# A change to a kernel

A Trainium2 kernel in raw Bass. Each change is traced through the code before it is run; then its result is given, and at the end why.

## The inputs

From the reference program:

~~~python
kernel_name = 'mk_decoder_postln_d1_seqx_r4_689a29'
~~~

The reference program's inputs, by name, type and shape:

~~~text
x: float32 [8, 256, 512]
fside_S2_0: float32 [256]
ctx_2048: float32 [8, 256, 512]
L0_attn_q1_w: float32 [512, 512]
L0_attn_k1_w: float32 [512, 512]
L0_attn_q2_w: float32 [512, 512]
L0_attn_k2_w: float32 [512, 512]
L0_attn_v_w: float32 [512, 512]
L0_attn_o_w: float32 [512, 512]
L0_attn_lambda_param: float32 [16]
L0_xattn_k: float32 [32, 512]
L0_ffn_w1: float32 [1365, 512]
L0_ffn_w3: float32 [1365, 512]
L0_ffn_w2: float32 [512, 1365]
~~~

## The kernel

This version passes the check below. Parts that the changes do not touch are left out, as marked.

~~~python
from contextlib import ExitStack
import numpy as np
import concourse.bass as bass
from concourse import mybir
F32 = mybir.dt.float32
F16 = mybir.dt.float16
I32 = mybir.dt.int32
ALU = mybir.AluOpType
ACT = mybir.ActivationFunctionType
AX = mybir.AxisListType.X
RMAX = bass.bass_isa.ReduceOp.max
RADD = bass.bass_isa.ReduceOp.add
ds = bass.ds
P = 128
B, S, D = 8, 256, 512
# ... lines 16 to 30 left out
CX, CQ1, CK1, CK, CLAM, CX1, CQ2, CK2, CV, CO = range(10)
W_COL = (CQ1, CK1, CQ2, CK2, CV, CO)
NMAX = 10
def wait(eng, sem, value):
    if not (isinstance(value, int) and value <= 0):
        eng.wait_ge(sem, value)
def wait_alone(eng, sem, value, passed):
    if not (isinstance(value, int) and value <= 0):
        eng.wait_ge(sem, value)
        if not isinstance(value, int):
            eng.sem_inc(passed, 1)
class Chain:
    def __init__(self, eng, sem, base=0, passed=None):
        self.eng, self.sem, self.base, self.passed, self.n = eng, sem, base, passed, 0
    def then(self, ins):
        self.n += 1
        ins.then_inc(self.sem, 1)
        wait_alone(self.eng, self.sem, self.base + self.n, self.passed)
RSQRT_STEPS = 1 + 1 + 3 * 4
def rsqrt(chain, eng, out, var, tmp, which=slice(None)):
    safe, square = (x[:, which] for x in tmp)
    chain.then(eng.tensor_scalar(safe, var, EPS, None, ALU.add))
    chain.then(eng.tensor_scalar(out.bitcast(I32), safe.bitcast(I32), -0.5, RSQRT_SEED, ALU.mult, ALU.add))
    for _ in range(3):
        chain.then(eng.tensor_tensor(square, out, out, ALU.mult))
        chain.then(eng.tensor_tensor(square, square, safe, ALU.mult))
        chain.then(eng.tensor_scalar(square, square, -0.5, 1.5, ALU.mult, ALU.add))
        chain.then(eng.tensor_tensor(out, out, square, ALU.mult))
ROOT_STEPS = 2 + 3 * 2
ROOT_SEED = RSQRT_SEED - float(2 ** 22 + 2 ** 30)
def root_column(chain, eng, out, var, tmp):
    neg_half, ratio = tmp
    chain.then(eng.tensor_scalar(neg_half, var, EPS, -0.5, ALU.add, ALU.mult))
    chain.then(eng.tensor_scalar(out.bitcast(I32), neg_half.bitcast(I32), -0.5, ROOT_SEED, ALU.mult, ALU.add))
    for _ in range(3):
        chain.then(eng.tensor_scalar(ratio, out, out, neg_half, ALU.mult, ALU.mult))
        chain.then(eng.tensor_scalar(out, ratio, 1.5, out, ALU.add, ALU.mult))
X_PART = KC * S // 2
def x_part(k):
    return slice(k * X_PART, (k + 1) * X_PART)
QK_PARTS = 4 * NBLK
def part_count(i, blk):
    return i // 2 * 2 * NBLK + 2 * blk + i % 2 + 1
def part_of(whole, blk):
    return whole.rearrange("p (c n) -> p c n", c=KC)[:, :, blk * P:(blk + 1) * P]
def weight_hi(act, t, w, staged, i):
    act.activation(w, staged, ACT.Copy, scale=t["scale"][:, W_COL[i]:W_COL[i] + 1]).then_inc(t["w_hi_ready"], 1)
def weight_lo(dve, t, w_lo, w_hi, staged, i, at):
    dve.wait_ge(t["w_hi_ready"], at)
    dve.scalar_tensor_tensor(out=w_lo, in0=staged, scalar=t["scale"][:, W_COL[i]:W_COL[i] + 1],
                             in1=w_hi, op0=ALU.mult, op1=ALU.subtract).then_inc(t["w_lo_ready"], 1)
INV_LAG, SPREAD_LAG, MIX_LAG, TR_LAG, PV_LAG, O_LAG, O_HI_LAG, O_LO_LAG = 1, 2, 2, 4, 4, 5, 5, 5
# ... lines 83 to 96 stand in the diff
PIECES = 3 * HC
PIECE_SLOTS = 3
CHUNK = WCOLS // B
TOEP_FILTERS = 8
TOEP_PARTS = 2 * FILTERS // TOEP_FILTERS
TOEP_SLOTS = 3
TOEP_AT = {(1, 1): 0, (2, 1): 1, (3, 1): 2, (3, 3): 3, (4, 1): 4, (5, 1): 5, (5, 3): 6, (6, 1): 7}
PAIRS = 2 * NBLK
FIRST, FULL, LAST = (
    dict(project=p, close=c, v_own=vo, v_first=v, o=o, resid=r, stats=st, y1=y, yT=yt) for p, c, vo, v, o, r, st, y, yt in
    ((True, False, {3: 0, 5: 1}, 13, (), (), (), (), ()),
     (True, True, {1: 1}, 13, (5, 9), (6, 10), (7, 11), (13, 14), (15,)),
     (False, True, {1: 1}, None, (5, 7), (6, 8), (7, 9), (11, 12), (13, 15))))
COPIES = 3
O_BUFS = NBLK + 1
def o_at(q, blk):
    return (q * NBLK + blk) % O_BUFS
def stack_count(n):
    return 16 * COPIES * (n + 1)
STACK_HALVES = (slice(0, 3, 2), slice(0, 4, 3), slice(1, 3))
PHASES = (slice(CX, CK1 + 1), slice(CK, CK2 + 1), slice(CV, CO + 1))
def gate_source(d, h):
    return bass.AP(tensor=d["ctx_gate"].tensor, offset=h * 2 * CH * B // 2 * D, ap=[[B // 2 * D, 2 * CH], [0, CH], [1, B // 2 * D]])
LAST_PAIR = slice(24, 32)
EARLY = ((0, slice(0, 8)), (0, slice(8, 16)), (0, slice(16, 24)), (1, slice(0, 16)))
def conv_unit(pe, t, n):
    h, bp = n // (B // 2), n % (B // 2)
    for mb in range(KC):
        cols = slice(2 * (bp * KC + mb), 2 * (bp * KC + mb) + 2)
        for k, (x, half) in enumerate(((t["prod_hi"], 0), (t["prod_hi"], 1), (t["prod_lo"], 0))):
            ins = pe.matmul(t["ps_s"][:, n % 2, mb * P:D], x[:, h % 2, cols].rearrange("p g i j -> p (g i j)"),
                            t["toep"][:, h % TOEP_SLOTS, half, 0:D - mb * P],
                            start=(mb == 0 and k == 0), stop=(mb == KC - 1 and k == 2), skip_group_check=True)
    return ins
def product_part(dve, t, h, at):
    n = at.stop - at.start
    rows = t["y1T"][:].rearrange("p q (c r s) -> p (q c r) s", c=KC // 2, r=2)[:, at, h * CH:(h + 1) * CH]
    cols = t["ctx_cols"][h % 2].rearrange("p (g j) -> p g j", j=CH)[:, at]
    return dve.tensor_tensor(t["prod"][:, h % 2, at], rows.unsqueeze(3).broadcast_to([P, n, CH, CH]),
                             cols.unsqueeze(2).broadcast_to([P, n, CH, CH]), ALU.mult)
def product_hi(act, t, h, at):
    return act.copy(t["prod_hi"][:, h % 2, at], t["prod"][:, h % 2, at])
def product_lo(pool, t, h, at):
    return pool.tensor_tensor(t["prod_lo"][:, h % 2, at], t["prod"][:, h % 2, at], t["prod_hi"][:, h % 2, at], ALU.subtract)
def attention(nc, t, d):
    with ExitStack() as ctx:
        sb = lambda name, shape, dt: ctx.enter_context(nc.sbuf_tensor(name, shape, dt))
        sem = lambda name: ctx.enter_context(nc.semaphore(name))
        w_hi, w_lo, ident = 0, 1, t["ident"]
        w4 = lambda half, i: t["w"](half, i).rearrange("p (c n) -> p c n", c=KC)
        x_hi, x_lo, xT, qk, w_chunk = (t[k] for k in ("x_hi", "x_lo", "xT", "qk", "w_chunk"))
        x_stage = t["stack_room"]
# ... lines 149 to 202 left out
        ps_p = ctx.enter_context(nc.psum_tensor("ps_p", [P, 2, S], F32))
# ... lines 204 to 224 left out
        cmax_done, cmax_ready, ctx_row_done, ctx_row_ready, ctx_all_done = (
            sem("cmax_done"), sem("cmax_ready"), sem("ctx_row_done"), sem("ctx_row_ready"), sem("ctx_all_done"))
        table_loaded = sem("table_loaded")
        ctx_chain, ctx_scale_ready, ones_ready = sem("ctx_chain"), sem("ctx_scale_ready"), sem("ones_ready")
        wsum_ready, wall_done, limit_chain = sem("wsum_ready"), sem("wall_done"), sem("limit_chain")
# ... lines 230 to 244 left out
        def _(sp):
# ... lines 246 to 275 left out
                    sp.dma_start(t["first_pieces"][c], d["wpieces"][c]).then_inc(t["piece_loaded"][c], 16)
            def step(b, par, now):
                n, m = b + 1, b - 1
                if now["project"]:
                    wait_alone(sp, chunk_summed, n * 3, passed)
                    sp.dma_start(w_chunk[:], d["wffn"][:, :, ds(n * CHUNK, CHUNK)]).then_inc(chunk_loaded, 16)
                for blk in range(NBLK):
                    if (b, blk) in CTX_LOAD_AT:
                        load_ctx(CTX_LOAD_AT.index((b, blk)))
                    if now == LAST and blk == 1:
                        first_loads()
                    if blk == 2:
                        wait_alone(sp, resid_done, b * SB, passed)
                        sp.dma_start(x_rows[:].rearrange("p (o s) n -> p o s n", o=1),
                                     d["x"][ds(b, 1)].rearrange("o (s p) n -> p o s n", p=P)).then_inc(rows_loaded, 16)
                    if now["close"] and blk == 3:
                        wait_alone(sp, y1_ready, (m + 1) * SB, passed)
                        sp.dma_start(d["y1_rows"][ds(m, 1)].rearrange("o (s p) n -> p o s n", p=P),
                                     y1[:, 1 - par, :, :].rearrange("p (o s) n -> p o s n", o=1)).then_inc(y1_stored, 16)
                        wait_alone(sp, y1_stored, 16 * (m + 1), passed)
                    if now["project"]:
                        wait_alone(sp, qk_lo, n * PAIRS + 2 * blk + 2, passed)
                        wait_alone(sp, scores_done, b * H + 4 * blk + 4, passed)
                        for row, halves in enumerate(STACK_HALVES):
                            sp.dma_start(stack[HD * row:HD * row + HD, blk, :, :, :, :], qk[:, blk % 2, halves, :, :]).then_inc(stacked[blk], 16)
                    if (b, blk) in TOEP_AT:
                        toeplitz(TOEP_AT[b, blk])
            def drain():
                m = B - 1
                sp.wait_ge(y1_ready, (m + 1) * SB)
                sp.dma_start(d["y1_rows"][ds(m, 1)].rearrange("o (s p) n -> p o s n", p=P),
                             y1[:, 1, :, :].rearrange("p (o s) n -> p o s n", o=1)).then_inc(y1_stored, 16)
                sp.wait_ge(y1_stored, 16 * (m + 1))
            def load_x(n):
                if n >= 2:
                    sp.wait_ge(t["w_lo_ready"], part_count(n // 2, NBLK - 1))
                sp.dma_start(x_at(n), d["xT"][:, n * KC * S:(n + 1) * KC * S]).then_inc(x_loaded[n], 16)
            def load_weight(i):
                sp.dma_start(staged(i), d["wproj"][:, i, :]).then_inc(w_loaded[i], 16)
            def stack_copies(blk):
                sp.wait_ge(qk_lo, NBLK + blk + 1)
                for row, halves in enumerate(STACK_HALVES):
                    sp.dma_start(stack[HD * row:HD * row + HD, blk, :, :, :, :], qk_at(blk)[:, halves, :, :]).then_inc(stacked[blk], 16)
            load_x(0)
            sp.dma_start(filt, d["filt"]).then_inc(filt_loaded, 16)
            sp.dma_start(lam[:], d["lam"].rearrange("(o h) -> o h", o=1).broadcast_to([P, H])).then_inc(lam_loaded, 16)
            for i in range(4):
                load_weight(i)
            load_x(1)
            load_weight(4)
            sp.dma_start(w_chunk[:], d["wffn"][:, :, 0:CHUNK]).then_inc(chunk_loaded, 16)
            sp.wait_ge(t["w_lo_ready"], part_count(1, NBLK - 1))
# ... lines 328 to 336 stand in the diff
            stack_copies(2)
            stack_copies(3)
            steps(sp, step, drain)
        @block.tensor
        def _(pe):
            def v_product(at, s):
                for c in range(KC):
                    for k, (x, w) in enumerate(((x_hi, w_hi), (x_lo, w_hi), (x_hi, w_lo))):
                        ins = pe.matmul(ps_g[:], x[:, at, c * S + s * P:c * S + s * P + P], w4(w, 4)[:, c, :],
                                        start=(c == 0 and k == 0), stop=(c == KC - 1 and k == 2))
                ins.then_inc(v_done, 1)
            def y1_transposes(q, k):
                for c in range(2):
                    for s in range(SB):
                        ins = pe.matmul(ps_g[:, c * S + s * P:c * S + s * P + P],
                                        y1[:, q % 2, s, (2 * k + c) * P:(2 * k + c + 1) * P], ident[:],
                                        start=True, stop=True, is_transpose=True, skip_group_check=True)
                ins.then_inc(yT_done, 1)
            def step(b, par, now):
                n, m = b + 1, b - 1
                for slot in range(H):
                    blk, j = slot // PER_BLK, slot % PER_BLK
                    if j == 0:
                        pe.wait_ge(stacked[blk], stack_count(b))
                    wait(pe, exp_done, b * H + slot - 1)
                    if now == FIRST and slot == 1:
                        pe.wait_ge(qk_lo, PAIRS)
                    for w in range(2):
                        for s in range(SB):
                            ins = pe.matmul(ps_s[:, 2 * (slot % 2) + w, s, :], stack[:, blk, j, 0, w, s * P:s * P + P],
                                            stack[:, blk, j, 1, w, :], start=True, stop=True)
                    ins.then_inc(scores_done, 1)
                    if (at := lagging(b, par, slot, TR_LAG, now)) is not None:
                        q, h, _ = at
                        pe.wait_ge(mix_done, q * H + h + 1)
                        wait(pe, mixedT_ready, q * H + h)
                        for kb in range(SB):
                            for s in range(SB):
                                ins = pe.matmul(ps_t[:, kb, s * P:s * P + P], mixed[:, h % 2, s, kb * P:kb * P + P], ident[:],
                                                start=True, stop=True, is_transpose=True, skip_group_check=True)
                        ins.then_inc(tr_done, 1)
                    if now["project"] and slot % 2 == 0:
                        blk, w_at = slot // 4, slot % 4
                        if slot == 0:
                            pe.wait_ge(x_lo_ready, (n + 1) * 2)
                        if n > 1 or slot > 0:
                            pe.wait_ge(qk_lo, n * PAIRS + slot // 2)
                        for i in range(2):
                            for c in range(KC):
                                for k, (w, x) in enumerate(((w_hi, x_hi), (w_hi, x_lo), (w_lo, x_hi))):
                                    ins = pe.matmul(ps_p[:, i, :], w4(w, w_at + i)[:, c, blk * P:blk * P + P],
                                                    x[:, 1 - par, c * S:c * S + S], start=(c == 0 and k == 0), stop=(c == KC - 1 and k == 2))
# ... lines 389 to 406 left out
                        y1_transposes(m - 1, 1)
                    if slot in now["o"]:
                        s = now["o"].index(slot)
                        if s == 1:
                            pe.wait_ge(resid_done, m * SB + 1)
                        else:
                            pe.wait_ge(v_ready, (b + 1) * SB)
                            wait(pe, yT_ready, m * 2)
                            pe.wait_ge(t["w_lo_ready"], QK_PARTS + 4)
                        for c in range(KC):
                            if s == 0:
                                pe.wait_ge(o_lo_ready, m * NBLK + c + 1)
                            for k, (o, w) in enumerate(((o_hi, w_hi), (o_lo, w_hi), (o_hi, w_lo))):
                                ins = pe.matmul(ps_g[:], o[:, o_at(m, c), s * P:s * P + P], w4(w, 5)[:, c, :],
                                                start=(c == 0 and k == 0), stop=(c == KC - 1 and k == 2))
                        ins.then_inc(proj_done, 1)
                    if slot in now["yT"]:
                        k = now["yT"].index(slot)
                        pe.wait_ge(y1_ready, (m + 1) * SB)
                        if k == 1:
                            pe.wait_ge(yT_ready, m * 2 + 1)
                        elif now["project"]:
                            pe.wait_ge(v_ready, n * SB + 1)
                        else:
                            pe.wait_ge(resid_done, (m + 1) * SB)
                        y1_transposes(m, k)
                    if (at := lagging(b, par, slot, PV_LAG, now)) is not None and at[1] % PER_BLK == PER_BLK - 1:
                        q, last, qp = at
                        blk = last // PER_BLK
                        if blk == 0:
                            pe.wait_ge(v_ready, (q + 1) * SB)
                        wait(pe, o_whole_ready, q * NBLK + blk)
                        pe.wait_ge(mixedT_ready, q * H + last + 1)
                        for kb in range(SB):
                            for j in range(PER_BLK):
                                h = blk * PER_BLK + j
                                ins = pe.matmul(ps_o[HD * j:HD * j + HD, 0:S], v[:, qp, kb, h * HD:h * HD + HD], mixedT[:, h % PER_BLK, kb, :],
                                                start=(kb == 0), stop=(kb == SB - 1), skip_group_check=True)
                        pe.wait_ge(inv_spread_ready, q * NBLK + blk + 1)
                        for s in range(SB):
                            ins = pe.matmul(ps_o[:, S + s * P:S + s * P + P], inv_spread[:, s, :], ident[:],
                                            start=True, stop=True, is_transpose=True, skip_group_check=True)
                        ins.then_inc(pv_done, 1)
                    if now == FIRST and slot == X_ROW_SLOT:
                        pe.wait_ge(v_ready, SB)
                        pe.wait_ge(xmax_ready, 1)
                        pe.matmul(ps_g[0:1, 0:P], x_max[:, LATE_X:LATE_X + 1], ident[:], start=True, stop=True, is_transpose=True,
                                  skip_group_check=True).then_inc(x_row_done, 1)
                    if now == FIRST and slot == X_TAKE_SLOT:
                        pe.wait_ge(ones_ready, 1)
                        pe.wait_ge(x_put, 1)
# ... lines 458 to 463 stand in the diff
                        pe.wait_ge(ctx_row_ready, 1)
                        pe.matmul(ps_p[:, 1, P:P + 1], ones[0:1, :], ctx_row[:], start=True, stop=True, skip_group_check=True).then_inc(ctx_all_done, 1)
                    if now == LAST and slot == WALL_SLOT:
                        pe.wait_ge(qk_lo, B * PAIRS)
                        pe.wait_ge(ones_ready, 1)
                        pe.wait_ge(wsum_ready, 1)
                        pe.matmul(ps_p[:, 0, 0:3], ones[:], wsum[:], start=True, stop=True, skip_group_check=True).then_inc(wall_done, 1)
            def drain():
                m, last = B - 1, (B - 1) * H
                bank = lambda k: ps_s[:, k]
                def transposes(h, out):
                    pe.wait_ge(mix_done, last + h + 1)
                    for kb in range(SB):
                        for s in range(SB):
                            ins = pe.matmul(out[:, kb, s * P:s * P + P], mixed[:, h % 2, s, kb * P:kb * P + P], ident[:],
                                            start=True, stop=True, is_transpose=True, skip_group_check=True)
                    ins.then_inc(tr_done, 1)
                def project(s, c):
                    out = bank(1).rearrange("p a n -> p (a n)") if s == 0 else ps_g[:]
                    for k, (o, w) in enumerate(((o_hi, w_hi), (o_lo, w_hi), (o_hi, w_lo))):
                        ins = pe.matmul(out, o[:, o_at(m, c), s * P:s * P + P], w4(w, 5)[:, c, :], start=(c == 0 and k == 0), stop=(c == KC - 1 and k == 2))
                    if c == KC - 1:
                        ins.then_inc(proj_done, 1)
                pe.wait_ge(mixedT_ready, last + 12)
                transposes(12, ps_t)
                pe.wait_ge(limit_chain, 1)
                pe.wait_ge(ctx_chain, 1)
                transposes(13, ps_p)
                pe.wait_ge(exp_done, last + 15)
                transposes(14, bank(0))
                pe.wait_ge(yT_ready, m * 2)
                for c in range(2):
                    pe.wait_ge(o_lo_ready, m * NBLK + c + 1)
                    for s in range(SB):
                        project(s, c)
                pe.wait_ge(exp_done, last + 16)
                transposes(15, bank(2))
                pe.wait_ge(mixedT_ready, last + 13)
                pe.wait_ge(inv_spread_ready, B * NBLK)
                for s in range(SB):
                    ins = pe.matmul(ps_t[:, 0, s * P:s * P + P], inv_spread[:, s, :], ident[:], start=True, stop=True, is_transpose=True,
                                    skip_group_check=True)
                ins.then_inc(spread_done, 1)
                pe.wait_ge(o_whole_ready, B * NBLK - 1)
                pe.wait_ge(mixedT_ready, last + 16)
                for kb in range(SB):
                    for j in range(PER_BLK):
                        h = H - PER_BLK + j
                        ins = pe.matmul(ps_o[HD * j:HD * j + HD, 0:S], v[:, 1, kb, h * HD:h * HD + HD], mixedT[:, j, kb, :],
                                        start=(kb == 0), stop=(kb == SB - 1), skip_group_check=True)
                ins.then_inc(pv_done, 1)
# ... lines 515 to 547 left out
        def _(act):
# ... lines 549 to 555 left out
            def split_x(n, par, k):
                act.wait_ge(x_loaded[n], 16)
                wait(act, v_done, (n - 1) * SB)
                if n >= 2:
                    act.wait_ge(x_scales_ready, 1)
                act.activation(x_hi[:, par, x_part(k)], x_at(n)[:, x_part(k)], ACT.Copy, scale=scale_of_x(n)).then_inc(x_hi_ready, 1)
# ... lines 562 to 566 left out
            def step(b, par, now):
# ... lines 568 to 572 left out
                for slot in range(H):
# ... lines 574 to 611 left out
                        y1T_copy(m, k)
                    if slot == YT_LATE and m >= 1:
                        y1T_copy(m - 1, 1)
                    if now == LAST and slot == COLS_SLOT:
                        act.wait_ge(ctx_scale_ready, 1)
                        for h in range(2):
                            act.wait_ge(t["cols_loaded"][h], 16)
                            act.activation(t["ctx_cols"][h], t["ctx_cols"][h], ACT.Copy, scale=t["ctx_scal"][:, 0:1]).then_inc(t["cols_scaled"], 1)
                    if now["project"] and slot in SUM_SLOTS:
                        k = SUM_SLOTS.index(slot)
                        act.wait_ge(chunk_loaded, (n + 1) * 16)
                        act.activation(w_chunk[:, k, :], w_chunk[:, k, :], ACT.Abs, accum_out=t["w_sums"][:, n, k:k + 1]).then_inc(chunk_summed, 1)
                    if now == FIRST and slot in FIRST_X_HI_SLOTS:
                        split_x(n + 1, par, FIRST_X_HI_SLOTS.index(slot))
            def drain():
                m, last = B - 1, (B - 1) * H
                def copy_mixed(h, src):
                    act.wait_ge(tr_done, last + h + 1)
                    act.copy(mixedT[:, h % PER_BLK, :, :], src).then_inc(mixedT_ready, 1)
                def o_high(blk):
                    act.wait_ge(o_whole_ready, m * NBLK + blk + 1)
                    act.copy(o_hi[:, o_at(m, blk), :], o_whole[:]).then_inc(o_hi_ready, 1)
                copy_mixed(12, ps_t[:])
                copy_mixed(13, ps_p[:])
                for k in range(2):
                    act.wait_ge(t["early_prod"], k + 1)
                    product_hi(act, t, *EARLY[k]).then_inc(t["early_hi"], 1)
                o_high(2)
                copy_mixed(14, ps_s[:, 0])
                copy_mixed(15, ps_s[:, 2])
                act.wait_ge(spread_done, 1)
                act.copy(inv_rows[:], ps_t[:, 0, :]).then_inc(inv_rows_ready, 1)
                o_high(3)
                for k in range(2, 4):
                    act.wait_ge(t["early_prod"], k + 1)
                    product_hi(act, t, *EARLY[k]).then_inc(t["early_hi"], 1)
                for k in range(2):
                    act.wait_ge(yT_done, m * 2 + k + 1)
                    pair = t["y1T"][:, m - 1:m + 1, :].rearrange("p q (c r s) -> p (q c) r s", c=KC // 2, r=2)
                    act.copy(pair[:, 2 * k:2 * k + 2, 1, :], ps_s[:, 2 + k]).then_inc(yT_ready, 1)
            def pair_hi(p):
                w, blk = p // NBLK, p % NBLK
                act.wait_ge(qk_done, p + 1)
                act.copy(qk_at(blk)[:, 0:4:2, w, :], ps_s[:, p % 4]).then_inc(qk_hi, 1)
            def qk_weights(w, blk):
                for i in (2 * w, 2 * w + 1):
                    weight_hi(act, t, part_of(t["w"](0, i), blk), part_of(staged(i), blk), i)
            act.wait_ge(ones_ready, 1)
            act.copy(wsum[:, 0:1], ones[:, 0:1]).then_inc(table_loaded, 1)
            act.wait_ge(scaled, 1)
            for k in range(2):
# ... lines 663 to 687 stand in the diff
            score_scales = [load_scales(0), load_scales(1)]
            steps(act, step, drain)
            act.wait_ge(yT_ready, 2 * B)
        @block.gpsimd
        def _(pool):
            def ratio_of(q, h):
                pool.wait_ge(exp_done, q * H + h + 1)
                pool.tensor_scalar(share[:, h % 4], sums[:, h % 4, 0], t["neg_lam"][:, h:h + 1], None, ALU.mult).then_inc(share_ready, 1)
                pool.wait_ge(share_ready, q * H + h + 1)
                pool.wait_ge(inv_done, q * H + h + 1)
                pool.tensor_tensor(ratio[:, h % 4], share[:, h % 4], inv[:, h % (2 * PER_BLK), 1], ALU.mult).then_inc(ratio_ready, 1)
            def step(b, par, now):
                m = b - 1
                for slot in range(H):
                    if (at := lagging(b, par, slot, INV_LAG, now)) is not None:
                        ratio_of(at[0], at[1])
                    if (at := lagging(b, par, slot, SPREAD_LAG, now)) is not None and at[1] % PER_BLK == PER_BLK - 1:
                        q, h, _ = at
                        blk = h // PER_BLK
                        wait_alone(pool, inv_done, q * H + h + 1, passed)
                        wait_alone(pool, pv_done, q * NBLK + blk, passed)
                        heads = slice(blk % 2 * PER_BLK, blk % 2 * PER_BLK + PER_BLK)
                        pool.tensor_copy(inv_spread[:].rearrange("p s (j d) -> p s j d", j=PER_BLK),
                                         inv[:, heads, 0, :].rearrange("p j s -> p s j").unsqueeze(3).broadcast_to([P, SB, PER_BLK, HD]))\
                            .then_inc(inv_spread_ready, 1)
                    if (at := lagging(b, par, slot, O_LO_LAG, now)) is not None and at[1] % PER_BLK == PER_BLK - 1:
                        q, h, _ = at
                        blk = h // PER_BLK
                        pool.wait_ge(o_whole_ready, q * NBLK + blk + 1)
                        pool.tensor_copy(o_hi[:, o_at(q, blk), :], o_whole[:]).then_inc(o_hi_ready, 1)
                        pool.wait_ge(o_hi_ready, q * NBLK + blk + 1)
                        pool.tensor_tensor(o_lo[:, o_at(q, blk), :], o_whole[:], o_hi[:, o_at(q, blk), :], ALU.subtract).then_inc(o_lo_ready, 1)
                    if now["close"] and slot == now["stats"][-1]:
                        wait_alone(pool, moments_done, (m + 1) * SB, passed)
                        rsqrt(Chain(pool, rstd_chain, m * RSQRT_STEPS, passed), pool, rstd[:], moments[:, :, 1], nt)
                    if b >= 1 and b + 2 < B and slot in X_HI_SLOTS:
                        k, n = X_HI_SLOTS.index(slot), b + 2
                        pool.wait_ge(x_loaded[n], 16)
                        pool.wait_ge(v_done, (n - 1) * SB)
                        pool.wait_ge(x_scales_ready, 1)
                        pool.tensor_scalar(x_hi[:, par, x_part(k)], x_at(n)[:, x_part(k)], scale_of_x(n), None, ALU.mult).then_inc(x_hi_ready, 1)
            def drain():
                ratio_of(B - 1, H - 1)
                pool.wait_ge(inv_done, B * H)
                pool.wait_ge(pv_done, B * NBLK - 1)
                heads = slice(PER_BLK, 2 * PER_BLK)
                pool.tensor_copy(inv_spread[:].rearrange("p s (j d) -> p s j d", j=PER_BLK),
                                 inv[:, heads, 0, :].rearrange("p j s -> p s j").unsqueeze(3).broadcast_to([P, SB, PER_BLK, HD]))\
                    .then_inc(inv_spread_ready, 1)
                for k in range(4):
                    pool.wait_ge(t["early_hi"], k + 1)
# ... lines 739 to 749 left out
        def _(dve):
# ... lines 751 to 784 left out
            def weight_limits():
                mean, scal = t["w_mean"], t["ffn_scal"]
                dve.wait_ge(wall_done, 1)
                ch = Chain(dve, limit_chain)
# ... lines 789 to 797 left out
            def split_x(n, par, k):
                dve.wait_ge(x_hi_ready, n * 2 + k + 1)
                wait(dve, v_done, (n - 1) * SB)
                dve.scalar_tensor_tensor(out=x_lo[:, par, x_part(k)], in0=x_at(n)[:, x_part(k)], scalar=scale_of_x(n),
                                         in1=x_hi[:, par, x_part(k)], op0=ALU.mult, op1=ALU.subtract).then_inc(x_lo_ready, 1)
            def step(b, par, now):
                n, m = b + 1, b - 1
                for slot in range(H):
# ... lines 806 to 864 left out
                    x_slots = FIRST_X_LO_SLOTS if now == FIRST else X_LO_SLOTS
                    if n + 1 < B and slot in x_slots:
                        split_x(n + 1, par, x_slots.index(slot))
                    if now == FIRST and slot in X_MAX_SLOTS:
                        for k in range(LATE_X):
                            if X_MAX_SLOTS[k] == slot:
                                x_maximum(2 + k)
                    if now == FIRST and slot == X_MAX_SLOTS[-1]:
                        dve.wait_ge(xmax_done, LATE_X)
                        dve.tensor_reduce(x_max[:, LATE_X:LATE_X + 1], x_max[:, 0:LATE_X], AX, ALU.max).then_inc(xmax_ready, 1)
                    if now == FIRST and slot == X_PUT_SLOT:
                        x_put_rows()
                    if now == FIRST and slot == X_SCALE_SLOT:
# ... lines 878 to 881 left out
                    if now == FIRST and slot == 0:
                        pair_lo(PAIRS - 1)
# ... lines 884 to 888 left out
                    if (b, slot) in CTX_MAX_AT:
                        ctx_maximum(CTX_MAX_AT.index((b, slot)))
                    if now == LAST and slot == CTX_SUM_SLOT:
                        dve.wait_ge(cmax_done, CTX_CHUNKS)
                        dve.tensor_reduce(ctx_max[:, CTX_CHUNKS:CTX_CHUNKS + 1], ctx_max[:, 0:CTX_CHUNKS], AX, ALU.max).then_inc(cmax_ready, 1)
                    if now == LAST and slot == CTX_PUT_SLOT:
                        dve.wait_ge(ctx_row_done, 1)
                        dve.tensor_reduce(ctx_row[:], ps_p[0:1, 1, 0:P], AX, ALU.max).then_inc(ctx_row_ready, 1)
                    if now == LAST and slot == CTX_SCALE_SLOT:
# ... lines 898 to 965 left out
                    ch.then(dve.tensor_scalar(t["scale"][:, CK:CK + 1], t["scale"][:, CK:CK + 1], 8192.0, None, ALU.mult))
                    ch.then(dve.tensor_scalar(t["scale"][:, CLAM:CLAM + 1], t["scale"][:, CLAM:CLAM + 1], 0.5, None, ALU.mult))
                    at = slice(CX1, CK2 + 1)
                ch.then(dve.tensor_scalar(t["scale"][:, at], t["scale"][:, at], 4.0, None, ALU.mult))
                dve.nop().then_inc(scaled, 1)
            def pair_lo(p):
                w, blk = p // NBLK, p % NBLK
                dve.wait_ge(qk_hi, p + 1)
                dve.tensor_tensor(qk_at(blk)[:, 1:4:2, w, :], ps_s[:, p % 4], qk_at(blk)[:, 0:4:2, w, :], ALU.subtract).then_inc(qk_lo, 1)
            def qk_weights(w, blk):
                for i in (2 * w, 2 * w + 1):
                    weight_lo(dve, t, part_of(t["w"](1, i), blk), part_of(t["w"](0, i), blk), part_of(staged(i), blk), i, part_count(i, blk))
            def score_unscale():
                un = t["unscale"]
                ch.then(dve.reciprocal(un[:, CX:CK2 + 1], t["scale"][:, CX:CK2 + 1]))
                ch.then(dve.tensor_tensor(prep_tmp[:, 2:3], un[:, CQ1:CQ1 + 1], un[:, CK1:CK1 + 1], ALU.mult))
                ch.then(dve.tensor_tensor(prep_tmp[:, 3:4], un[:, CQ2:CQ2 + 1], un[:, CK2:CK2 + 1], ALU.mult))
                ch.then(dve.tensor_scalar(scale_base[:, 0:2], prep_tmp[:, 2:4], float(HD) ** -0.5, None, ALU.mult))
                for n, c in enumerate((CX, CX1)):
                    ch.then(dve.tensor_scalar(t["score_scale"][:, 2 * n:2 * n + 2], scale_base[:, 0:2], un[:, c:c + 1], un[:, c:c + 1], ALU.mult, ALU.mult))
                ch.then(dve.tensor_scalar(t["neg_lam"][:], lam[:], -1.0, None, ALU.mult))
                ch.then(dve.tensor_scalar(t["neg_score_scale"][:, 0:4], t["score_scale"][:, 0:4], -1.0, None, ALU.mult))
                dve.nop().then_inc(unscaled, 1)
            def attention_unscale():
                un = t["unscale"]
                ch.then(dve.reciprocal(un[:, CV:CO + 1], t["scale"][:, CV:CO + 1]))
                ch.then(dve.tensor_tensor(prep_tmp[:, 2:3], un[:, CV:CV + 1], un[:, CO:CO + 1], ALU.mult))
                ch.then(dve.tensor_tensor(scale_base[:, 2:3], un[:, CLAM:CLAM + 1], prep_tmp[:, 2:3], ALU.mult))
                for n, c in enumerate((CX, CX1)):
                    ch.then(dve.tensor_tensor(t["attn_unscale"][:, n:n + 1], scale_base[:, 2:3], un[:, c:c + 1], ALU.mult))
            def x_first_maximum(n, c):
                dve.wait_ge(x_loaded[n], 16)
                ch.then(dve.tensor_reduce(part_max[:, c:c + 1], x_at(n), AX, ALU.max, apply_absolute_value=True))
            ch.then(dve.memset(part_max[:], 0.0))
            x_first_maximum(0, CX)
            dve.wait_ge(filt_loaded, 16)
            ch.then(dve.tensor_reduce(part_max[0:FILTERS, CK:CK + 1], filt, AX, ALU.max, apply_absolute_value=True))
            dve.wait_ge(lam_loaded, 16)
            ch.then(dve.tensor_reduce(part_max[:, CLAM:CLAM + 1], lam[:], AX, ALU.max, apply_absolute_value=True))
            ch.then(dve.tensor_scalar(part_max[:, CLAM:CLAM + 1], part_max[:, CLAM:CLAM + 1], 1.0, None, ALU.add))
            weight_max(0)
            weight_max(1)
            dve.nop().then_inc(max_ready, 1)
            weight_max(2)
            scale_of(0)
            for k in range(2):
                split_x(0, 0, k)
            qk_weights(0, 0)
            qk_weights(0, 1)
            weight_max(3)
            x_first_maximum(1, CX1)
# ... lines 1017 to 1043 stand in the diff
PAIRS_B = B // 2
UNITS = FILTERS * PAIRS_B
TOKENS = 2 * CH
ROWS = FILTERS // 2
TILE_UNITS = 4 * PAIRS_B
TILES = FILTERS // 4
GATED = 6
Y2_BUFS = 3
HID_AT, HID_SLOTS, LATE, DOWN_LAG = 7, 13, 5, 2
TERNARY_LAG = 1
PIECE_AT = (4, 7, 10, 13, 16, 19, 22, 25)
W_AT, U_AT, U_COPY_AT, Z_AT, Y1S_AT = (2, 10), (4, 12), (4, 12), (6, 14), (7, 15)
RESID_AT, Y2_AT, Y2T_AT, Y2_HI_AT, Y2_LO_AT = (10, 2), (12, 4), (13, 5), (13, 5), (14, 6)
SUM_AT, RESID3_AT, OUT_AT, COLS_AT = 1, 5, 9, 3
def convolution_feed_forward(nc, t, d):
    with ExitStack() as ctx:
        sb = lambda name, shape, dt: ctx.enter_context(nc.sbuf_tensor(name, shape, dt))
        sem = lambda name: ctx.enter_context(nc.semaphore(name))
        ident, ternary, inv_mean, scal, toep, ctx_cols, first_pieces = (
            t[k] for k in ("ident", "ternary", "inv_mean", "ffn_scal", "toep", "ctx_cols", "first_pieces"))
        gate_rows = [rows.rearrange("p (b n) -> p b n", n=D) for rows in t["gate_rows"]]
        toep_loaded, cols_loaded, cols_scaled, gate_rows_loaded, piece_loaded = (
            t[k] for k in ("toep_loaded", "cols_loaded", "cols_scaled", "gate_rows_loaded", "piece_loaded"))
        prod, prod_hi, prod_lo, conv_done = (t[k] for k in ("prod", "prod_hi", "prod_lo", "conv_done"))
        gated = sb("gated", [P, GATED, D], F32)
        pick = sb("pick", [P, 2, 4 * CH], F32)
        same = sb("same", [P, P // CH], F32)
        skip = sb("skip", [P, ROWS], F32)
        skip_mix = sb("skip_mix", [P, P], F32)
        y1_rows = sb("y1_tok", [P, 2, D], F32)
        ctx_rows = sb("ctx_tok", [P, 2, D], F32)
        gate_in = sb("gate_in", [P, D], F32)
        spread = sb("spread", [P, D], F32)
        stats = sb("stats2", [P, 2, 2, 6], F32)
        moments = sb("moments2", [P, 2, 2, 2], F32)
        rstd = sb("rstd2", [P, 2, 2], F32)
        nt = [sb(f"newton2_{k}", [P, 2, 2], F32) for k in range(2)]
        y2 = sb("y2", [P, Y2_BUFS, 2, D], F32)
        y2_hi = sb("y2_hi", [P, 2, KC, 2 * P], F16)
        y2_lo = sb("y2_lo", [P, 2, KC, 2 * P], F16)
        h1 = sb("h1", [P, 2, S], F32)
        g = sb("g", [P, 2, S], F32)
        g_hi = sb("g_hi", [P, 4, S], F16)
        g_lo = sb("g_lo", [P, 4, S], F16)
        late_pieces = sb("late_pieces", [P, PIECE_SLOTS - 1, 3 * D], F32)
        rounded = sb("rounded", [P, 2, D], F32)
        pieces = lambda c: first_pieces[c] if c < PIECE_SLOTS else late_pieces[:, c % PIECE_SLOTS - 1, :] if c % PIECE_SLOTS else first_pieces[0]
        ps_c, ps_r, ps_f = t["ps_s"][:, 0:2], t["ps_s"][:, 2], t["ps_s"][:, 3]
        ps_h = ctx.enter_context(nc.psum_tensor("ps_h", [P, 2, 2, S], F32))
        ps_y = ctx.enter_context(nc.psum_tensor("ps_y", [P, 2, D], F32))
        rows_loaded = [sem(f"token_rows_loaded{k}") for k in range(2)]
        skip_loaded, stored = sem("skip_loaded"), [sem(f"stored{k}") for k in range(2)]
# ... lines 1096 to 1559 left out
~~~

## The check

Each version is built for the chip and then run in the instruction-level simulator with its race detector on. The run must end, and the outputs must be finite and agree with the reference within bounds. A version can fail by a data race, a semaphore race, a deadlock, NaN or inf, wrong values, a read of memory that it has not written, or a refusal by the build. The simulator fills memory that was never written with NaN and refuses most reads of bytes that still belong to an earlier tile.

## Change 1, to the kernel above

~~~diff
--- before.py
+++ after.py
@@ -83,14 +83,14 @@
 YT_LATE = 3
 SUM_SLOTS = (7, 10, 14)
 X_HI_SLOTS, X_LO_SLOTS = (5, 9), (8, 12)
-FIRST_X_HI_SLOTS, FIRST_X_LO_SLOTS = (11, 12), (13, 15)
+FIRST_X_HI_SLOTS, FIRST_X_LO_SLOTS = (12, 13), (14, 15)
 LATE_X = B - 2
-X_MAX_SLOTS, X_ROW_SLOT, X_PUT_SLOT, X_TAKE_SLOT, X_SCALE_SLOT = (3, 4, 5, 6, 7, 7), 8, 9, 9, 10
+X_MAX_SLOTS, X_ROW_SLOT, X_PUT_SLOT, X_TAKE_SLOT, X_SCALE_SLOT = (3, 4, 5, 6, 7, 7), 8, 9, 10, 11
 CTX_CHUNKS = 8
-CTX_MAX_AT = ((1, 2), (2, 2), (3, 2), (4, 2), (5, 2), (6, 2), (7, 1), (7, 3))
-CTX_LOAD_AT = ((0, 3), (1, 1), (2, 1), (3, 1), (4, 1), (5, 1), (6, 1), (6, 3))
+CTX_MAX_AT = ((1, 2), (2, 2), (3, 2), (4, 2), (5, 2), (5, 4), (6, 2), (6, 4))
+CTX_LOAD_AT = ((0, 3), (1, 1), (2, 1), (3, 1), (4, 1), (4, 3), (5, 1), (5, 3))
 COLS_SLOT = 10
-CTX_SUM_SLOT, CTX_ROW_SLOT, CTX_PUT_SLOT, CTX_TAKE_SLOT, CTX_SCALE_SLOT = 4, 5, 6, 6, 7
+CTX_SUM_SLOT, CTX_ROW_SLOT, CTX_PUT_SLOT, CTX_TAKE_SLOT, CTX_SCALE_SLOT = 0, 3, 4, 6, 7
 V_LO_SLOTS, UNSCALE_SLOT = (1, 2), 4
 OUT_HI_SLOTS, OUT_LO_AT = (6, 8), ((0, 14), (1, 2))
 WSUM_SLOT, WALL_SLOT, LIMIT_SLOT = 0, 1, 2
@@ -328,9 +328,9 @@
             load_weight(5)
             load_x(2)
             load_x(3)
+            stack_copies(0)
             sp.wait_ge(filt_lo_ready, 1)
             sp.dma_start(d["filt_halves"].rearrange("a f n -> f a n"), filt_halves).then_inc(filt_stored, 16)
-            stack_copies(0)
             stack_copies(1)
             for n in range(4, B):
                 load_x(n)
@@ -458,6 +458,7 @@
                         pe.matmul(ps_g[:, P:P + 1], ones[0:1, :], x_row[:], start=True, stop=True, skip_group_check=True).then_inc(x_take_done, 1)
                     if now == LAST and slot == CTX_ROW_SLOT:
                         pe.wait_ge(cmax_ready, 1)
+                        pe.wait_ge(limit_chain, 1)
                         pe.matmul(ps_p[0:1, 1, 0:P], ctx_max[:, CTX_CHUNKS:CTX_CHUNKS + 1], ident[:], start=True, stop=True, is_transpose=True,
                                   skip_group_check=True).then_inc(ctx_row_done, 1)
                     if now == LAST and slot == CTX_TAKE_SLOT:
@@ -663,25 +664,25 @@
                 split_x(0, 0, k)
             for blk in range(NBLK):
                 qk_weights(0, blk)
+            pair_hi(0)
+            pair_hi(1)
             act.wait_ge(scaled, 2)
+            qk_weights(1, 0)
+            pair_hi(2)
+            qk_weights(1, 1)
+            pair_hi(3)
+            qk_weights(1, 2)
+            pair_hi(4)
+            qk_weights(1, 3)
             act.activation(filt_halves[:, 0, :], filt, ACT.Copy, scale=t["scale"][0:FILTERS, CK:CK + 1]).then_inc(filt_hi_ready, 1)
-            pair_hi(0)
-            qk_weights(1, 0)
-            pair_hi(1)
-            qk_weights(1, 1)
-            qk_weights(1, 2)
-            pair_hi(2)
-            qk_weights(1, 3)
-            pair_hi(3)
+            pair_hi(5)
+            split_x(1, 1, 0)
+            split_x(1, 1, 1)
+            pair_hi(6)
+            pair_hi(7)
             act.wait_ge(chunk_loaded, 16)
             for k in range(3):
                 act.activation(w_chunk[:, k, :], w_chunk[:, k, :], ACT.Abs, accum_out=t["w_sums"][:, 0, k:k + 1]).then_inc(chunk_summed, 1)
-            pair_hi(4)
-            split_x(1, 1, 0)
-            split_x(1, 1, 1)
-            pair_hi(5)
-            pair_hi(6)
-            pair_hi(7)
             act.wait_ge(scaled, 3)
             weight_hi(act, t, t["w"](0, 4), staged(4), 4)
             act.wait_ge(unscaled, 1)
@@ -1017,27 +1018,27 @@
             dve.nop().then_inc(max_ready, 1)
             for blk in range(2, NBLK):
                 qk_weights(0, blk)
+            pair_lo(0)
+            pair_lo(1)
             scale_of(1)
+            qk_weights(1, 0)
+            pair_lo(2)
+            qk_weights(1, 1)
+            pair_lo(3)
+            pair_lo(4)
+            qk_weights(1, 2)
+            qk_weights(1, 3)
+            score_unscale()
+            pair_lo(5)
             dve.wait_ge(filt_hi_ready, 1)
             dve.scalar_tensor_tensor(out=filt_halves[:, 1, :], in0=filt, scalar=t["scale"][0:FILTERS, CK:CK + 1],
                                      in1=filt_halves[:, 0, :], op0=ALU.mult, op1=ALU.subtract).then_inc(filt_lo_ready, 1)
-            qk_weights(1, 0)
-            pair_lo(0)
-            qk_weights(1, 1)
-            pair_lo(1)
-            qk_weights(1, 2)
-            pair_lo(2)
-            qk_weights(1, 3)
-            pair_lo(3)
-            score_unscale()
-            pair_lo(4)
             weight_max(4)
             weight_max(5)
             dve.nop().then_inc(max_ready, 1)
-            pair_lo(5)
+            pair_lo(6)
             split_x(1, 1, 0)
             split_x(1, 1, 1)
-            pair_lo(6)
             scale_of(2)
             steps(dve, step, drain)
 GROUPS = KC * B
~~~

### Trace

1. Hunks in order.
   - Constants: FIRST x_hi slots go from (11,12) to (12,13), x_lo from (13,15) to (14,15). X_TAKE goes 9→10 and X_SCALE 10→11 (bank `ps_g`). Context chunks 5, 6, 7 load at (4,3), (5,1), (5,3) and are reduced at (5,4), (6,2), (6,4). CTX sum/row/put slots become 0/3/4 (`ps_p`).
   - SP: `stack_copies(0)` comes before the `filt_lo_ready` wait.
   - PE: a new wait `limit_chain >= 1` before the context row transpose.
   - ACT prologue: `pair_hi`, `qk_weights(1,*)`, the filter high half, `split_x(1)` and the chunk sums are reordered.
   - DVE prologue: the same for `pair_lo`, `scale_of(1)`, `score_unscale`, the filter low half and `split_x(1)`.

2. Do the ACT and DVE prologues deadlock? ACT issues hi0, hi1 and then waits `scaled` 2. DVE runs lo0 (`qk_hi`≥1) and lo1 (≥2), both before `scale_of(1)`, so neither needs `scaled` 2. Then ACT runs W10, hi2, W11, hi3, W12, hi4, W13, filt, hi5, split, hi6, hi7. DVE runs W10, lo2, W11, lo3, lo4, W12, W13, unscale, lo5, filt_lo, and so on. DVE lo4 needs hi4, which needs PE pair 4. Its operands are the w=1, blk=0 weights: `part_count(3,0)` = 8+0+1+1 = 10, reached by DVE W10, which precedes lo4. Its bank is `ps_s[:,0]`, freed by lo0. Pair 7 needs count 16, reached by W13, and bank 3, freed by lo3; both precede the wait for hi7. The PE prologue is left out, but its visible producers come early enough. No cycle appears.

3. Do the counted semaphores keep their meaning? `w_hi_ready` is incremented by W00..W03 then W10..W13, the same sequence as before. `weight_lo` for i=3, blk=2 waits 8+4+1+1 = 14; ACT reaches 14 at the end of W12. `qk_hi` and `qk_lo` still rise in pair order. Each value keeps its producer.

4. SP: `stack_copies(0)` waits `qk_lo` ≥ 5, which is lo4. DVE reaches lo4 without `filt_lo_ready` or `filt_stored`. The earlier loads wait `w_lo_ready` ≥ 8, met by W03. The filter DMA then waits for a DVE instruction standing after lo5, and `stack_copies(1)` wants `qk_lo` 6. This progresses.

5. Can an early stack copy overwrite `filt` or `filt_halves`? Before the change the store of `filt_halves` and `stack_copies(0)` were both in flight with no completion wait between them. Blk 0 likely does not share bytes with `filt_halves`. For `filt` itself the placement is left out.

6. `x_stage = t["stack_room"]`: is x 1 overwritten? DVE `split_x(1,1,*)` now follows lo6, while `stack_copies(2)` waits `qk_lo` ≥ 7, which is lo6. If `x_at(1)` lay in stack blk 2, this would race. In the old order the splits followed lo5, so blk 0 and blk 1 copies could already overlap them; x 1 was in neither. blk 3 waits for 8, which is `pair_lo(PAIRS - 1)` in step 0, slot 0, still after the splits. Only blk 2 would hurt, and the definition of `x_at` is left out. This stays an open risk, not a finding.

7. `ps_p` in the LAST step. PE slot 1 writes `ps_p[:, 0, 0:3]`; DVE slot 2 `weight_limits` waits `wall_done` and runs a chain on `limit_chain`. PE slot 3 would write the same bank while DVE reads it, and the PSUM page makes that a collision. The added `pe.wait_ge(limit_chain, 1)` stands before the transpose; the drain uses the same count before reusing `ps_p`. The first chain link is taken as the PSUM read, its line being left out. DVE put at slot 4 waits `ctx_row_done`, PE take at slot 6 waits `ctx_row_ready`, and scale is at slot 7. The order is sound.

8. Context chunks: all eight are reduced by (6,4), before the sum at (7,0), which waits `cmax_done` 8. Loads precede their maxima: (4,3)→(5,4), (5,1)→(6,2), (5,3)→(6,4). If load 5 had to wait for maximum 4 at (5,2), SP would hold only blk 3 copies, first needed at step 5 slot 4. That does not close a cycle.

9. FIRST `ps_g`: row at PE 8, put at DVE 9, take at PE 10, scale at DVE 11, v product of x 1 at PE 13. `lagging` gives head 9 at slot 13, mixed on DVE in slot 11, perhaps ahead of the scale read. The wait before the slot 13 product is in left-out lines, so this margin cannot be closed fully. ACT slots 12 and 13 wait `x_scales_ready`; DVE slots 14 and 15 wait `x_hi_ready`. `x_hi[:,0]` was last read by v at slot 5, guarded by `v_done` 2.

10. Chunk sums after hi7 still read a loaded `w_chunk`. SP waits for `chunk_summed` 3 before reloading, so nothing is lost.

11. Weighing: no certain fault was found. Residual risks are a data race on x 1 in stack blk 2, and on `ps_g` at slot 13. The riskiest new access is the slot 3 transpose into `ps_p`, closed by `pe.wait_ge(limit_chain, 1)`. The forecast is a pass.

Verdict before the run: it passes the check (chance of passing: 71 in 100).

### Result

The version passed the check.

## Why change 1 passed

A near version failed with a data race:

~~~text
PsumBankConflict: PSUM bank conflict (core 0): PE WRITE(ps_p) and the earlier DVE READ(ps_p) both use PSUM bank 6, partitions 0-31, and nothing orders them: the earlier instruction is DVE instruction #812 and engine PE is only synchronized with DVE instructions through #809.
Prior Instruction I-8788 : DVE TensorScalarPtr wait:S[wall_done]>=1 out=[dt.float32@w_mean_set:[[3, 128], [1, 3]]] in=[dt.float32@ps_p_set:[[512, 128], [1, 3]], 0.0000014308608342616935] op0=AluOpType.mult reverse0=False op1=AluOpType.bypass reverse1=False apply_transpose=False is_tensor_scalar_addr=False is_scalar_tensor_tensor=False is_tensor_tensor_scan=False negate_second_output=False  update:S[limit_chain]++1
[cut]
~~~

From that version to this one:

~~~diff
--- before.py
+++ after.py
@@ -459,4 +459,5 @@
                     if now == LAST and slot == CTX_ROW_SLOT:
                         pe.wait_ge(cmax_ready, 1)
+                        pe.wait_ge(limit_chain, 1)
                         pe.matmul(ps_p[0:1, 1, 0:P], ctx_max[:, CTX_CHUNKS:CTX_CHUNKS + 1], ident[:], start=True, stop=True, is_transpose=True,
                                   skip_group_check=True).then_inc(ctx_row_done, 1)
~~~

The place most easily broken is the context row transpose into `ps_p[0:1, 1, 0:P]` at `CTX_ROW_SLOT` 3. `ps_p` is `[P, 2, S]` in F32, 2048 bytes per partition, so both halves share one PSUM bank. In the last step the wall sums are in `ps_p[:, 0, 0:3]`, and DVE reads them in `weight_limits`.

Before the change `CTX_SUM_SLOT` was 4, after `LIMIT_SLOT` 2. DVE's `cmax_ready` therefore came after that read, and `pe.wait_ge(cmax_ready, 1)` covered it. With the sum at slot 0, `cmax_ready` can be reached before the read, and PE no longer waits for it.

The near version shows this: PE's write of `ps_p` against DVE instruction #812, I-8788, in bank 6, with PE synchronized only through #809. That read carries `update:S[limit_chain]++1`, so the added `pe.wait_ge(limit_chain, 1)` waits for exactly that instruction. The deciding rule is from the message and from the Trainium skill's PSUM page: two engines on one bank and quadrant must be ordered, even at disjoint columns.

The trace in hindsight. The forecast was right. Step 7 decided it: it put both accesses in one bank and named the added wait. It did not say why `cmax_ready` had stopped being enough, which is the move of the sum from slot 4 to slot 0. It took the first `limit_chain` link as the PSUM read with that line left out; the message confirms it.

One clause of step 8 is too narrow: at step 4, blk 3, `load_ctx` stands before the `y1_rows` store as well as before the blk 3 stack copies, so a wait there would hold that store too, not "only blk 3 copies".

Steps 5, 6 and 9 rested on left-out lines: the placement of `filt`, the definition of `x_at`, and the wait before the slot 13 product. The pass clears these in the simulator for this version; no chip run is shown. The passing version shows no second fault.

To carry over. When a reduction is moved earlier on an engine, check whether its semaphore also covered, by queue order, a read of the PSUM bank that the waiting engine writes next; if the reduction now stands before that read and no other wait covers it, that read needs its own wait.
